# A change to a kernel

A Trainium2 kernel in raw Bass. Each change is traced through the code before it is run; then its result is given, and at the end why.

## The inputs

From the reference program:

~~~python
kernel_name = 'mk_metaformer_d2_conv_nchw1024_r4_f7f9a3'
~~~

The reference program's inputs, by name, type and shape:

~~~text
x: float32 [32, 256, 14, 14]
L0_conv_c1_centroids: float32 [64, 16, 4]
L0_conv_c1_lut: float32 [64, 16, 64]
L0_conv_c1_invt: float32 []
L0_conv_c2_centroids: float32 [64, 16, 9]
L0_conv_c2_lut: float32 [64, 16, 64]
L0_conv_c2_invt: float32 []
L0_conv_c3_centroids: float32 [16, 16, 4]
L0_conv_c3_lut: float32 [16, 16, 256]
L0_conv_c3_invt: float32 []
L0_conv_bn1_g: float32 [64]
L0_conv_bn1_b: float32 [64]
L0_conv_bn2_g: float32 [64]
L0_conv_bn2_b: float32 [64]
L0_conv_bn3_g: float32 [256]
L0_conv_bn3_b: float32 [256]
L0_ffn_router_w: float32 [32, 256]
L0_ffn_expert_weights: float32 [32, 256, 256]
L1_conv_W1: float32 [8, 16, 256]
L1_conv_b1: float32 [8, 16]
L1_conv_W2: float32 [8, 256, 16]
L1_conv_b2: float32 [8, 256]
L1_conv_Wg: float32 [8, 256]
L1_conv_bg: float32 [8]
L1_ffn_Wm: float32 [256, 256]
L1_ffn_bm: float32 [256]
L1_ffn_expert_emb: float32 [32, 16]
L1_ffn_W1: float32 [16, 32, 128]
L1_ffn_b1: float32 [16, 128]
L1_ffn_W2: float32 [16, 128, 32]
L1_ffn_b2: float32 [16, 32]
L1_ffn_Wo: float32 [256, 256]
L1_ffn_bo: float32 [256]
~~~

## The kernel

This version passes the check below. Parts that the changes do not touch are left out, as marked.

~~~python
from contextlib import ExitStack
import concourse.bass as bass
from concourse import mybir
F32 = mybir.dt.float32
F32R = mybir.dt.float32r
U32 = mybir.dt.uint32
ALU = mybir.AluOpType
ACT = mybir.ActivationFunctionType
AX = mybir.AxisListType
B, C, HH = 32, 256, 14
HW = HH * HH
IMGS = 2
CH = IMGS * HW
T = B // IMGS
SUB = 98
NSUB = CH // SUB
# ... lines 17 to 21 left out
NH, NE, HD, HID = 8, 16, 32, 128
NEG = -3.0e38
EPS_LN_C, EPS_LN_T = 1e-6, 1e-5
def wait(eng, sem, value):
    if not (isinstance(value, int) and value <= 0):
        eng.wait_ge(sem, value)
def staged(eng, front, back, count=T, slots=1, late=None):
# ... lines 29 to 46 left out
def build(nc, x, c1T, c2T, c3T, invts, lut1, lut2, lut3, bn1, bn2, bn3, routerT, w_moe,
          se_w1T, se_b1, se_w2T, se_b2, se_wgT, se_bg, wm, bm, emb, w1, b1, w2, b2, wo, bo, out):
    with ExitStack() as ctx:
        def sb(name, shape, dt=F32):
            return ctx.enter_context(nc.sbuf_tensor(name, shape, dt))
        def sem(name):
            return nc.alloc_semaphore(name=name)
# ... lines 54 to 122 left out
        s_zero, s_zf = sem("s_zero"), sem("s_zf")
# ... lines 124 to 126 left out
        s_const = sem("s_const")
        s_go = sem("s_go")
# ... lines 129 to 141 left out
        s_set = sem("s_set")
        s_iota = sem("s_iota")
        s_inv, s_cen = sem("s_inv"), [sem(f"s_cen{i}") for i in range(3)]
        s_lut = [sem(f"s_lut{i}") for i in range(3)]
# ... lines 146 to 245 left out
        class Centroids:
            def __init__(self, sb2, name, which, KP, blocks, per, groups, mask, bank):
# ... lines 248 to 258 left out
                self.small, self.w, self.cs, self.hi, self.ind = (sem(f"{name}_{x}") for x in ("small", "w", "cs", "hi", "ind"))
# ... lines 260 to 284 left out
            def indices(self, eng):
                ps = self.ps.rearrange("p (g c) -> p g c", g=self.groups)
                eng.wait_ge(self.cs, 1)
                eng.tensor_copy(self.c_hi, ps).then_inc(self.hi, 1)
                eng.wait_ge(self.hi, 1)
                eng.tensor_tensor(self.c_lo, ps, self.c_hi.bitcast(F32), ALU.subtract).then_inc(self.hi, 1)
                eng.scalar_tensor_tensor(out=self.c_tm, in0=self.c_hi.bitcast(F32), scalar=row16[:, 0:1],
                                         in1=b_sel[:, 0:self.groups], op0=ALU.mult, op1=ALU.add).then_inc(self.hi, 1)
                eng.wait_ge(self.hi, 3)
                eng.scalar_tensor_tensor(out=self.ind_w[:], in0=self.c_lo, scalar=row17[:, 0:1],
                                         in1=self.c_tm, op0=ALU.mult, op1=ALU.add).then_inc(self.ind, 1)
        class Norm:
            def __init__(self, name, eps, bank=None):
                self.eps = eps
                self.bank = psM[:] if bank is None else bank
                self.mean, self.dev, self.sqr, self.var, self.log, self.rstd, self.done = (
                    sem(f"{name}_{x}") for x in ("mean", "dev", "sqr", "var", "log", "rstd", "done"))
# ... lines 302 to 326 left out
        def bn_coefs(name, halves, P, gb):
            s = sem(f"{name}_bn")
# ... lines 329 to 353 left out
        def amm8(name, first, KP, which, lut_s, blocks, mask, Y, SR):
            per = 64 // blocks
            with phase() as c2:
# ... lines 357 to 378 left out
                S = {x: sem(f"{name}_{x}") for x in (
                    "wr", "one", "full", "frow", "xsum", "mean", "dev", "sqr", "sqs", "var", "ln", "rstd", "nrm", "vr", "nsc", "max",
                    "tr", "nmt", "sc", "exp", "z", "lz", "rec", "bc", "mul", "look", "lut", "out", "st")}
                ld = [sem(f"{name}_ld{u}") for u in range(3)]
# ... lines 383 to 691 left out
        def bn_pairs(name, gb):
            s = sem(f"{name}_bn")
# ... lines 694 to 724 left out
        s_pad0, s_pad, s_padst = sem("s_pad0"), sem("s_pad"), [sem(f"s_padst{q}") for q in range(PQ)]
# ... lines 726 to 748 left out
        with phase() as c2:
# ... lines 750 to 762 left out
            S = {x: sem(f"c_{x}") for x in (
# ... lines 764 to 837 left out
                                mm = eng.matmul(ps4[:, i, 0:HALF], b_sel[p:p + 32, 0], rzb[p:p + 32], start=True, stop=True)
                            mm.then_inc(S["bc"], 1)
                        if live(f):
                            wait(eng, S["max"], (f + 1) * NSUB)
                            for sub in range(NSUB):
                                mm = eng.transpose(psN[:, 0, sub * SUB:(sub + 1) * SUB], nm[:, sub], ident[0:SUB, 0:SUB])
                            mm.then_inc(S["tr"], 1)
                        if live(m):
                            wait(eng, S["exp"], m + 1)
                            wait(eng, S["max"], min(m + 2, T) * NSUB)
                            for i in range(4):
                                p = 32 * (2 * (i % 2) + i // 2)
                                mm = eng.matmul(psN[p:p + 32, 1, 0:HALF], z_sel[:, 2], exs[:, m % 2, i], start=True, stop=True,
                                                tile_position=(0, p))
                            mm.then_inc(S["z"], 1)
                @block.vector
                def _(eng):
                    def negmax(f, b):
                        wait(eng, S["nsc"], f * 2 + b + 1)
                        if b == 0:
                            wait(eng, S["tr"], f)
                        for h in range(2):
                            eng.tensor_reduce(nm[:, 2 * b + h, 64 * b:64 * b + 64].rearrange("p (j x) -> p j x", j=2)[:, :, 0:8],
                                              psN[0:SUB, b, h * 256:(h + 1) * 256].rearrange("p (j c k) -> p j c k", j=2, k=KC), AX.X,
                                              ALU.max, negate=True).then_inc(S["max"], 1)
                    def statistics(t):
                        wait(eng, S["out"], t + 1)
                        for o in range(2):
                            eng.bn_stats(stats[:, o, t], OUT[:, o, t])
                    K.scale(eng)
                    K.spread(eng)
                    eng.wait_ge(K.w, 2)
                    eng.tensor_copy(wb_r[:], wb.rearrange("p a k -> p (a k)")).then_inc(S["wr"], 1)
                    eng.tensor_copy(cb_r[:], cb.rearrange("p a k -> p (a k)")).then_inc(S["wr"], 1)
                    eng.wait_ge(S["one"], 2)
                    for s in range(T + 5):
                        f, l = s - 1, s - 3
                        if live(f):
                            negmax(f, 0)
                            negmax(f, 1)
                        if f == 0:
                            K.indices(eng)
                        if live(l):
                            wait(eng, S["bc"], l + 1)
                            wait(eng, S["lut"], l)
                            eng.tensor_tensor(at4[:], exs[:, l % 2], ps4[:, :, 0:HALF], ALU.mult).then_inc(S["mul"], 1)
                        if live(l - 2):
                            statistics(l - 2)
                @block.scalar
                def _(eng):
                    for s in range(T + 4):
                        n, f, m, l = s, s - 1, s - 2, s - 3
                        if live(m):
                            wait(eng, S["sc"], m + 1)
                            wait(eng, S["mul"], m - 1)
                            eng.activation(exs[:, m % 2], ps4[:, :, 0:HALF], ACT.Exp).then_inc(S["exp"], 1)
                        if live(n):
                            wait(eng, S["sc"], n - 2)
                            wait(eng, S["yr"], n - 2)
                            eng.activation(y[:, n % 3], YB[:, n], ACT.Relu, bias=bnb[:, 0:1], scale=bns[:, 0:1]).then_inc(S["y"], 1)
                        if live(l - 1):
                            wait(eng, S["lut"], l)
                            eng.activation(OUT[:, :, l - 1], psMO[:, :, 0:CH], ACT.Copy).then_inc(S["out"], 1)
                        if live(f):
                            wait(eng, S["tr"], f + 1)
                            eng.activation(nmT[:], psN[:, 0, 0:CH], ACT.Copy).then_inc(S["nmt"], 1)
                        if live(m):
                            wait(eng, S["z"], m + 1)
                            eng.activation(rzb[:], psN[:, 1, 0:HALF], ACT.Ln).then_inc(S["lz"], 1)
                            wait(eng, S["lz"], m + 1)
                            eng.activation(rzb[:], rzb[:], ACT.Exp, scale=-1.0).then_inc(S["rec"], 1)
# ... lines 909 to 915 stand in the diff
        q_wb = [sem(f"q_wb{a}") for a in range(3)]
        q_st = [sem(f"q_st{a}") for a in range(2)]
        w1_r = sb("w1_r", [128, NE, HID], F32R)
        b1_s = sb("b1_s", [HID, NE])
        b2_s = sb("b2_s", [128, 4])
        bo_s = sb("bo_s", [128, 2])
        foldm = sb("fold", [128, HD])
        rs16 = sb("rs16", [SUB, 6, NSUB * NH])
        rev16 = sb("rev16", [SUB, NE])
        rev_i = sb("rev_i", [SUB, NE], U32)
        wts = sb("wts", [128, CH])
        d_ctx = phase()
        def sbd(name, shape, dt=F32):
            return d_ctx.enter_context(nc.sbuf_tensor(name, shape, dt))
        w_moe_s = BIG
        SLOT = sbd("SLOT", [SUB, NT, 2], U32)
        P12 = sbd("P12", [SUB, NT, 2])
        EID = sbd("EID", [1, TILES], U32)
        GC = 2
        NGR = T // GC
        GS = GC * NSUB
        XB = 5
        r_ctx = ExitStack()
        def sbr(name, shape, dt=F32):
            return r_ctx.enter_context(nc.sbuf_tensor(name, shape, dt))
        router_s = sbr("router_s", [128, 2, E0])
        before = sbr("before", [SUB, SUB])
        before_r = sbr("before_r", [SUB, SUB], F32R)
        iota_i = sbr("iota_i", [SUB, E0 + TILES + 1], U32)
        rev = sbr("rev", [SUB, E0])
        tiles_f = sbr("tiles_f", [E0, TILES])
        expert_f = sbr("expert_f", [E0, 1])
        xnb = sbr("xnb", [SUB, XB, NSUB, C])
        dl = sbr("dl", [SUB, GS, E0])
        exa = sbr("exa", [SUB, GS, E0])
        am = sbr("am", [SUB, GS, E0])
        sc2 = sbr("sc2", [SUB, GS, E0])
        MK = sbr("MK", [SUB, 2, GS, E0])
        MS = sbr("MS", [SUB, GS, E0], F32R)
        MM = sbr("MM", [SUB, 2, GS, E0])
        mx = sbr("mx", [SUB, 6, GS])
        sl = sbr("sl", [SUB, 2, GS])
        rows_s = sbr("rows_s", [SUB, 2, E0])
        st = sbr("st", [E0, 2, 3])
        col = sbr("col", [E0, 8])
        vec = sbr("vec", [E0, 3])
        rhs_n = sbr("rhs_n", [E0, E0])
        rhs_v = sbr("rhs_v", [E0, 3, E0])
        owned = sbr("owned", [E0, TILES])
        pre = [at[:], rz[:]]
        psL, psP = psN[:, 0], psN[:, 1]
        tot_ps, nb_ps, rows_ps = psP[0:E0, 480:481], psP[0:E0, 481:482], psP[0:SUB, 288:288 + 2 * E0]
        D = {k: sem(f"d_{k}") for k in ("w", "set", "const", "pre", "relu", "x1", "mean", "dev", "sqr", "var", "log", "rstd", "nrm",
                                        "tr", "lgd", "ev", "dl", "exp", "top", "e2", "mask", "tot", "rank", "rhsn", "nb", "rhsv", "rows",
                                        "rowv", "slot", "own", "eid", "chain", "wm")}
        d_ld = [sem(f"d_ld{u}") for u in range(2)]
        d_sc = [sem(f"d_sc{b}") for b in range(XB)]
        def freed_by(e):
            last = 0
            for h in range(2):
                lo, hi = max(512 * e, T * CH * h), min(512 * e + 512, T * CH * (h + 1))
                if lo < hi:
                    last = max(last, (hi - 1 - T * CH * h) // CH + 1)
            return last
        def of_chunk(t):
            return V[:, :, t]
        with nc.Block() as block:
            @block.sync
            def _(eng):
                eng.dma_start(router_s[:], routerT.rearrange("(h p) e -> p h e", p=128)).then_inc(D["w"], 16)
                todo = sorted(range(E0), key=lambda e: (freed_by(e), e))
                def weights(chunks):
                    while todo and freed_by(todo[0]) <= chunks:
# ... lines 989 to 1000 left out
            def _(eng):
                eng.memset(before[:], 1.0).then_inc(D["set"], 1)
# ... lines 1003 to 1006 left out
                eng.memset(owned[:], 0.0).then_inc(D["set"], 1)
                eng.wait_ge(D["set"], 2)
                eng.affine_select(out=before[:], in_=before[:], compare_op=ALU.is_ge, fill=0.0, base=-1,
                                  pattern=[[1, SUB]], channel_multiplier=-1).then_inc(D["set"], 1)
# ... lines 1011 to 1013 left out
                eng.wait_ge(D["set"], 3)
# ... lines 1015 to 1272 left out
        X = {k: sem(f"x_{k}") for k in ("tr", "ev", "mm", "y")}
        x_ld = [sem(f"x_ld{u}") for u in range(2)]
        x_st = [sem(f"x_st{u}") for u in range(2)]
# ... lines 1276 to 1329 left out
        RT2 = 16
        EARLY = 2
# ... lines 1332 to 1338 left out
        def route_tile(r, i):
            if r < EARLY:
                return early_tile(2 + r % 2) if i == EXP else early[i]
            return rt[:, i + r % 2 if i == EXP else i]
        GATE_STORES = []
        for r in range(T):
            cuts = [r * CH] + [c for c in range(0, NTOK, UT) if r * CH < c < (r + 1) * CH] + [(r + 1) * CH]
            GATE_STORES.append([(a // UT, a % UT, a - r * CH, b - a) for a, b in zip(cuts, cuts[1:])])
        def stored_gates(r):
            return 16 * sum(len(s) for s in GATE_STORES[:r])
        def gates_ps(use):
            return ps4[:, 3, 64:64 + CH] if use < EARLY else psY[use % 2]
        def route(eng, r, steps):
# ... lines 1352 to 1355 left out
            for i in steps:
                if i == 0:
                    wait(eng, q_ex[r % 2], (r // 2 + 1) * 16)
                wait(eng, Q["rt"], r * RT2 + i)
# ... lines 1360 to 1366 left out
                    m = eng.tensor_tensor(L(EQ), L(EQ), revb, ALU.mult)
                if i in (4, 11):
                    m = eng.tensor_reduce(S_(2 if i == 4 else 3), L(EQ), AX.X, ALU.max)
                if i in (5, 12):
                    m = eng.tensor_tensor(L(M1 if i == 5 else M2), L(EQ), many(2 if i == 5 else 3), ALU.is_equal)
                if i == 6:
                    m = eng.reciprocal(S_(5), S_(4))
                if i == 7:
                    m = eng.scalar_tensor_tensor(out=L(L2), in0=L(M1), scalar=NEG, in1=L(EXP), op0=ALU.mult, op1=ALU.add)
                if i == 8:
                    m = eng.tensor_reduce(S_(1), L(L2), AX.X, ALU.max)
                if i == 13:
                    m = eng.tensor_tensor(L(M2), L(M1), L(M2), ALU.add)
                if i == 14:
                    m = eng.tensor_tensor(L(M2), L(EXP), L(M2), ALU.mult)
                if i == 15:
                    m = eng.tensor_tensor(L(M1), L(M2), many(5), ALU.mult)
                m.then_inc(Q["rt"], 1)
        def route_load(eng, r):
            wait(eng, Q["rt"], (r - 1) * RT2)
            eng.dma_start(route_tile(r, EXP).rearrange("p s e -> p (s e)"), ex_d.ap()[r]).then_inc(q_ex[r % 2], 16)
        def route_pe(eng, r, use):
            wait(eng, Q["rt"], (r + 1) * RT2)
            wait(eng, Q["got"], use if r < EARLY else use - 1)
            for s in range(NSUB):
                m = eng.transpose(gates_ps(use)[:, s * SUB:(s + 1) * SUB],
                                  route_tile(r, M1)[:, s * NH:(s + 1) * NH].rearrange("p h e -> p (h e)"), ident[0:SUB, 0:SUB])
            m.then_inc(Q["put"], 1)
        def route_copy(eng, r, use):
            wait(eng, Q["put"], use + 1)
            wait(eng, q_wst, stored_gates(r))
            eng.tensor_copy(wts[:], gates_ps(use)[:, 0:CH]).then_inc(Q["got"], 1)
        def route_store(eng, r, use):
            wait(eng, Q["got"], use + 1)
            for c, at_, off, n in GATE_STORES[r]:
                eng.dma_start(wt_d.ap()[c].rearrange("h e n -> (h e) n")[:, at_:at_ + n], wts[:, off:off + n]).then_inc(q_wst, 16)
        H = {k: sem(f"h_{k}") for k in ("w", "set", "scl", "w0", "y", "tr", "x2", "mean1", "dev1", "sq1", "var1", "log1", "rstd1", "n1",
                                        "ys", "gate", "max", "gexp", "hid", "div", "gtr", "gt", "bc", "mul", "w2", "sgx", "sig", "x3",
                                        "mean2", "dev2", "sq2", "var2", "log2", "rstd2", "n2", "lin", "hs", "hi", "lo", "lgd", "mx", "dl", "exp")}
        GB = 3
        h_g = [sem(f"h_g{b}") for b in range(GB)]
        f_hst = sem("f_hst")
        f_wst = [sem(f"f_wst{u}") for u in range(2)]
        hs_d = nc.dram_tensor("hs_d", [2, C, T * CH], F32)
        wt_d = nc.dram_tensor("wt_d", [-(-(T * CH) // 256), NH, NE, 256], F32)
        ex_d = nc.dram_tensor("ex_d", [T, SUB, NSUB * NH * NE], F32)
        HE = NH * NE
        SE_E = 8
        SC = sbd("SC", [128, T, 2, IMGS])
        gath = sbd("gath", [SUB, GB, NSUB * 2, C])
        yn = sbd("yn", [SUB, 2, NSUB, C])
        w1t = sbd("w1t", [128, 2, 128])
        wgt = sbd("wgt", [128, 2, SE_E])
        w2t = sbd("w2t", [128, C])
        b1t = sbd("b1t", [128, 1])
        b2t = sbd("b2t", [SE_E, C])
        bgt = sbd("bgt", [1, SE_E])
        gate = sbd("gate", [IMGS, 2, SE_E])
        gs = sbd("gs", [IMGS, 3])
        gT = sbd("gT", [SE_E, IMGS])
        hid = sbd("hid", [128, IMGS])
        sg = sbd("sg", [128, 2, IMGS])
        wm_s = sbd("wm_s", [128, 2, C])
        bm_s = sbd("bm_s", [128, 2])
        embd = sbd("embd", [128, 4, NE])
        dlf = sbd("dlf", [SUB, NSUB * NH, NE])
        exf = sbd("exf", [SUB, 2, NSUB * NH, NE])
        mxf = sbd("mxf", [SUB, NSUB * NH])
        hs = BIG[:, 2 * T * CH:2 * T * CH + 4 * CH].rearrange("p (u h c) -> p u h c", u=2, h=2)
        hs_r = xs.bitcast(F32R)
        sq2, rs2 = ex, at[:, 0]
# ... lines 1438 to 1445 stand in the diff
            return row.unsqueeze(1).to_broadcast([128, 2, CH])
        with nc.Block() as block:
            @block.sync
            def _(eng):
                for dst, src in ((w1t[:], se_w1T.rearrange("(h p) e -> p h e", p=128)), (wgt[:], se_wgT.rearrange("(h p) e -> p h e", p=128)),
                                 (w2t[:], se_w2T), (b1t[:], se_b1), (b2t[:], se_b2), (bgt[:], se_bg),
                                 (wm_s[:], wm.rearrange("(h p) e -> p h e", p=128)), (bm_s[:], bm)):
                    eng.dma_start(dst, src).then_inc(H["w"], 16)
                eng.wait_ge(H["set"], 1)
                for q in range(4):
                    eng.dma_start(embd[32 * q:32 * q + 32, q], emb).then_inc(H["w"], 16)
                for q in range(4):
                    eng.dma_start(w1_s[32 * q:32 * q + 32], w1).then_inc(Q["w"], 16)
                eng.dma_start(b1_s[:], b1).then_inc(Q["w"], 16)
                eng.dma_start(b2_s[:], b2).then_inc(Q["w"], 16)
                eng.dma_start(bo_s[:], bo).then_inc(Q["w"], 16)
                for c in range(T):
                    wait(eng, H["lo"], c + 1)
                    for i in range(2):
                        eng.dma_start(hs_d.ap()[i].rearrange("(h p) (t c) -> t p h c", h=2, t=T)[c], hs_r[:, i].bitcast(F32)).then_inc(f_hst, 16)
                    wait(eng, H["exp"], c + 1)
                    eng.dma_start(ex_d.ap()[c], exf[:, c % 2].rearrange("p s e -> p (s e)")).then_inc(f_wst[c % 2], 16)
                    if 2 <= c < 2 + EARLY:
# ... lines 1469 to 1481 stand in the diff
                eng.iota(rev_i[:], pattern=[[-1, NE]], base=NE, channel_multiplier=0).then_inc(Q["set"], 1)
                eng.wait_ge(Q["set"], 1)
                eng.tensor_copy(rev16[:], rev_i[:]).then_inc(Q["set"], 1)
                eng.memset(foldm[:], 0.0).then_inc(Q["set"], 1)
                for r in range(4):
                    eng.wait_ge(Q["set"], r + 3)
                    eng.affine_select(out=foldm[:], in_=foldm[:], compare_op=ALU.not_equal, fill=1.0,
                                      base=-32 * r, pattern=[[-1, HD]], channel_multiplier=1).then_inc(Q["set"], 1)
                def gather(c):
                    wait(eng, H["w0"], c - GB + 1)
                    wait(eng, H["y"], 2 * (c - GB + 1))
                    for s in range(NSUB):
                        for j in range(2):
                            eng.indirect_dma_start(gath[:, c % GB, 2 * s + j], None, yg_d.ap(),
                                                   bass.IndirectOffsetOnAxis(ap=SLOT[:, c * NSUB + s, j:j + 1], axis=0)).then_inc(h_g[c % GB], 16)
                def split(c):
                    wait(eng, H["hs"], c + 1)
                    wait(eng, f_hst, c * 32)
                    eng.tensor_copy(hs_r[:, 0], hs[:, c % 2]).then_inc(H["hi"], 1)
                    wait(eng, H["hi"], c + 1)
                    eng.tensor_tensor(hs_r[:, 1], hs[:, c % 2], hs_r[:, 0].bitcast(F32), ALU.subtract).then_inc(H["lo"], 1)
                LEAD = 8
                for c in range(T + LEAD):
                    if live(c):
                        gather(c)
                    if live(c - LEAD):
                        split(c - LEAD)
            @block.vector
            def _(eng):
                def weigh_second(c):
                    wait(eng, h_g[c % GB], (c // GB + 1) * 16 * NSUB * 2)
                    wait(eng, H["w0"], c + 1)
                    for s in range(NSUB):
                        m = eng.scalar_tensor_tensor(out=yn[:, c % 2, s], in0=gath[:, c % GB, 2 * s + 1],
                                                     scalar=P12[:, c * NSUB + s, 1:2], in1=yn[:, c % 2, s],
                                                     op0=ALU.mult, op1=ALU.add)
                        if s % 2 == 1:
                            m.then_inc(H["y"], 1)
                def add_experts(c):
                    wait(eng, H["tr"], c + 1)
                    eng.tensor_tensor(V[:, :, c], V[:, :, c], psN[:, :, 0:CH], ALU.add).then_inc(H["x2"], 1)
                def deviation_1(c):
                    wait(eng, H["mean1"], c + 1)
                    eng.tensor_tensor(OUT[:, :, c], V[:, :, c], both(psM[:, 0:CH]), ALU.subtract).then_inc(H["dev1"], 1)
                def normalise_1(c):
                    wait(eng, H["rstd1"], c + 1)
                    eng.tensor_tensor(OUT[:, :, c], OUT[:, :, c], both(rs[:]), ALU.mult).then_inc(H["n1"], 1)
                    wait(eng, H["n1"], c + 1)
                    eng.tensor_reduce(YS[:, c], OUT[:, :, c].rearrange("p h (b w) -> p h b w", b=IMGS), AX.X, ALU.add).then_inc(H["ys"], 1)
                def gate_max(c):
                    wait(eng, H["gate"], c + 1)
                    eng.tensor_reduce(gs[:, 0:1], gate_ps, AX.X, ALU.max, negate=True).then_inc(H["max"], 1)
                def gate_share(c):
                    wait(eng, H["gexp"], c + 1)
                    eng.reciprocal(gs[:, 2:3], gs[:, 1:2]).then_inc(H["div"], 1)
                    wait(eng, H["div"], 2 * c + 1)
                    eng.tensor_scalar(gate[:, 1], gate[:, 0], gs[:, 2:3], None, ALU.mult).then_inc(H["div"], 1)
                def gate_hidden(c):
                    wait(eng, H["bc"], c + 1)
                    wait(eng, H["hid"], c + 1)
                    eng.tensor_tensor(hid[:], hid[:], bc_ps, ALU.mult).then_inc(H["mul"], 1)
                def excite(c):
                    wait(eng, H["sgx"], c + 1)
                    eng.tensor_scalar(sg[:], sg[:], 1.0, None, ALU.add).then_inc(H["sig"], 1)
                    wait(eng, H["sig"], 2 * c + 1)
                    eng.reciprocal(SC[:, c], sg[:]).then_inc(H["sig"], 1)
                    wait(eng, H["sig"], 2 * c + 2)
                    for h in range(2):
                        for b in range(IMGS):
                            w_ = slice(b * HW, (b + 1) * HW)
# ... lines 1552 to 1572 left out
                for s in range(1, T + 7):
# ... lines 1574 to 1595 left out
                    if s == 3:
                        eng.wait_ge(Q["w"], 7 * 16)
                        eng.tensor_copy(w1_r[:], w1_s[:]).then_inc(Q["hi"], 1)
                    if s in (4, 5):
                        eng.wait_ge(Q["hi"], 1)
                        rows = slice(32 if s == 4 else 96, 64 if s == 4 else 128)
                        eng.tensor_tensor(w1_r[rows], w1_s[rows], w1_r[rows].bitcast(F32), ALU.subtract).then_inc(Q["hi"], 1)
                        eng.wait_ge(Q["set"], 2)
                    if s in EARLY_STEPS:
                        r, steps = EARLY_STEPS[s]
                        route(eng, r, steps)
                        if steps[-1] == RT2 - 1:
                            route_copy(eng, r, r)
            @block.scalar
            def _(eng):
# ... lines 1611 to 1650 left out
                def sigmoid_exp(c):
                    wait(eng, H["w2"], c + 1)
# ... lines 1653 to 1681 left out
            def _(eng):
# ... lines 1683 to 1729 left out
                def gate_out(c):
# ... lines 1731 to 1735 left out
                    m.then_inc(H["w2"], 1)
                def linear(c):
                    wait(eng, H["n2"], c + 1)
                    wait(eng, H["hs"], c)
                    for m_ in range(2):
                        for h in range(2):
                            m = eng.matmul(ps4[:, m_, 0:CH], wm_s[:, h, m_ * 128:(m_ + 1) * 128], vv[:, c % 2, h],
                                           start=(h == 0), stop=(h == 1))
                    m.then_inc(H["lin"], 1)
                def logits(c):
                    wait(eng, H["hs"], c + 1)
                    wait(eng, H["dl"], c)
                    for s in range(NSUB):
                        for m_ in range(2):
                            dst = psL[:, s * HE + m_ * 64:s * HE + m_ * 64 + 64]
                            m = eng.matmul(dst, hs[:, c % 2, m_, s * SUB:(s + 1) * SUB],
                                           embd[:].rearrange("p a e -> p (a e)"), start=True, stop=True)
                    m.then_inc(H["lgd"], 1)
                eng.wait_ge(H["w"], 16 * 12)
                eng.wait_ge(H["scl"], 1)
                for s in range(1, T + 7):
                    if live(s - 2):
                        mean_1(s - 2)
                    if live(s - 6):
                        linear(s - 6)
                    if live(s - 2):
                        wait(eng, H["dev1"], s - 1)
                    if live(s - 4):
                        gate_out(s - 4)
                    if live(s - 2):
                        variance_1(s - 2)
                    if live(s - 3):
                        gate_in(s - 3)
                    if live(s - 1):
                        turn(s - 1)
                    if live(s - 5):
                        variance_2(s - 5)
                    if live(s - 3):
                        gate_turn(s - 3)
                    if live(s - 6):
                        logits(s - 6)
                    if live(s - 3):
                        gate_spread(s - 3)
                    if live(s - 4):
                        mean_2(s - 4)
                    if s in EARLY_STEPS:
                        r, steps = EARLY_STEPS[s]
                        if steps[-1] == RT2 - 1:
                            route_pe(eng, r, r)
        d_ctx.close()
        BLK = 512
        UNITS = [(UT * (w // 2), UT, 4 * (w % 2), 4) for w in range(2 * (NTOK // UT))]
        UNITS.append((NTOK // UT * UT, NTOK % UT, 0, NH))
        NU = len(UNITS)
        NG = 4 * NU
        NB = 2
        PARTS = [(c * UT, min(UT, NTOK - c * UT)) for c in range(-(-NTOK // UT))]
        hid = BIG[:, 0:16 * BLK].rearrange("p (m c) -> p m c", m=8)
        gacc = BIG[:, 16 * BLK:20 * BLK].rearrange("p (a c) -> p a c", a=2)
        gsum = BIG[:, 20 * BLK:24 * BLK].rearrange("p (a c) -> p a c", a=2)
        wb = BIG[:, 24 * BLK:30 * BLK].rearrange("p (a c) -> p a c", a=3)
        fin = BIG[:, 30 * BLK:30 * BLK + 2 * UT].rearrange("p (a c) -> p a c", a=2)
        comb = ex[:].rearrange("p h c -> p (h c)")[:, 0:2 * UT].rearrange("p (a c) -> p a c", a=2)
        w2_s = sb("w2_s", [HID, NE, HD])
        wo_s = sb("wo_s", [128, 2, C])
        x_r = sb("x_r", [128, 2, NB * BLK], F32R)
        ps_ctx.close()
        psA = [ctx.enter_context(nc.psum_tensor(f"psA{a}", [128, NB * BLK], F32)) for a in range(3)]
        psY = [ctx.enter_context(nc.psum_tensor(f"psY{a}", [128, BLK], F32)) for a in range(2)]
        rt = sb("rt", [SUB, 6, NSUB * NH, NE])
        FOLD = {4 * w + 6: w for w in range(NU)}
        LAST = {8 * c + 11 + m_: (c, m_) for c in range(len(PARTS) - 1) for m_ in range(2)}
# ... lines 1808 to 1820 stand in the diff
        EXTRAS, EXTRA_USE, BLOCK_USE, uses = {}, {}, {}, EARLY
        for k in range(SLOTS):
            EXTRAS[k] = [kind for kind, table in (("last", LAST), ("route", ROUTE), ("fold", FOLD)) if k in table]
            for kind in EXTRAS[k]:
                EXTRA_USE[kind, k] = uses
                uses += 1
# ... lines 1827 to 1832 stand in the diff
        for tok, n in PARTS:
            cuts = [tok] + [c for c in range(0, NTOK, HW) if tok < c < tok + n] + [tok + n]
            STORES.append([(a // HW, a % HW, a - tok, b - a) for a, b in zip(cuts, cuts[1:])])
        def stored(c):
            return 16 * sum(len(s) for s in STORES[:c])
        def tokens(c):
            tok, n = PARTS[c]
            return V[:].rearrange("p h t c -> p h (t c)")[:, :, tok:tok + n]
        def heads_load(eng, w):
            wait(eng, Q["mm1"], 16 * (w - 1))
            tok, n, head, heads = UNITS[w]
            for r in range(4):
                eng.dma_start(x_r[32 * r:32 * r + 32, w % 2, 0:heads * n].bitcast(F32).rearrange("p (q c) -> p q c", q=heads),
                              hs_d.ap()[r // 2, 32 * head:32 * (head + heads), tok:tok + n].rearrange(
                                  "(q p) c -> p q c", q=heads)).then_inc(q_stk[w % 2], 16)
        def gates_load(eng, g):
            wait(eng, Q["got"], done_group(g - 3))
            tok, n, head, heads = UNITS[g // 4]
            for e in range(4):
                src = wt_d.ap()[tok // UT, head:head + heads, g % 4 * 4 + e, 0:n]
                eng.dma_start(wb[32 * e:32 * e + 32, g % 3].rearrange("p (q c) -> p q c", q=heads),
                              src.partition_broadcast(32)).then_inc(q_wb[g % 3], 16)
        with nc.Block() as block:
# ... lines 1856 to 1862 stand in the diff
                for k in range(SLOTS):
                    if k % 4 == 0 and k // 4 + 1 < NU:
                        heads_load(eng, k // 4 + 1)
                    for r in LOADS.get(k, ()):
                        route_load(eng, r)
                    if k in ROUTE:
                        route_store(eng, ROUTE[k], EXTRA_USE["route", k])
                    if k + 2 < NG:
                        wait(eng, q_wst, stored_gates(sum(need <= k + 2 for need in NEEDED)))
                        gates_load(eng, k + 2)
                    if k in LAST:
                        c, m_ = LAST[k]
                        wait(eng, Q["got"], EXTRA_USE["last", k] + 1)
                        for image, at_, off, n in STORES[c]:
                            eng.dma_start(out[image, m_ * 128:(m_ + 1) * 128, at_:at_ + n],
                                          fin[:, m_, off:off + n]).then_inc(q_st[m_], 16)
                for m_ in range(2):
                    eng.wait_ge(q_st[m_], stored(len(PARTS)))
            @block.gpsimd
            def _(eng):
                for w in range(NU):
                    for g in range(1, 4):
                        a = 3 * w + g - 1
                        wait(eng, Q["got"], done_group(4 * w + g))
                        wait(eng, Q["acc"], a)
                        eng.tensor_tensor(gacc[:, w % 2], gacc[:, w % 2], gsum[:, a % 2], ALU.add).then_inc(Q["acc"], 1)
            @block.tensor
            def _(eng):
                def first(m):
                    w = m // 16
                    if m % 16 == 0:
                        wait(eng, q_stk[w % 2], (w // 2 + 1) * 64)
                    wait(eng, Q["gel"], m - 2)
                    for b in range(NB):
                        mm = eng.matmul(psA[m % 3][:, b * BLK:(b + 1) * BLK], w1_r[:, m % 16],
                                        x_r[:, w % 2, b * BLK:(b + 1) * BLK], start=True, stop=True)
                    mm.then_inc(Q["mm1"], 1)
                def second(g, b):
                    use = BLOCK_USE[g, b]
                    wait(eng, Q["gel"], 4 * g + 4)
                    wait(eng, Q["got"], use - 1)
                    for e in range(4):
                        mm = eng.matmul(psY[use % 2][32 * e:32 * e + 32, :], w2_s[:, g % 4 * 4 + e],
                                        hid[:, (4 * g + e) % 8, b * BLK:(b + 1) * BLK], start=True, stop=True,
                                        tile_position=(0, 32 * e))
                    mm.then_inc(Q["put"], 1)
                def fold(w, use):
                    tok, n, head, heads = UNITS[w]
                    wait(eng, Q["acc"], 3 * w + 3)
                    wait(eng, Q["got"], use - 1)
                    for q in range(heads):
                        mm = eng.matmul(psY[use % 2][q % 4 * 32:q % 4 * 32 + 32, q // 4 * n:(q // 4 + 1) * n], foldm[:],
                                        gacc[:, w % 2, q * n:(q + 1) * n], start=True, stop=True,
                                        tile_position=(0, q % 4 * 32))
                    mm.then_inc(Q["put"], 1)
                def last(c, m_, use):
                    n = PARTS[c][1]
                    wait(eng, Q["got"], max(use - 1, EXTRA_USE["fold", 4 * min(2 * c + 1, NU - 1) + 6] + 1))
                    for h in range(2):
                        mm = eng.matmul(psY[use % 2][:, 0:n], wo_s[:, h, m_ * 128:(m_ + 1) * 128], comb[:, h, 0:n],
                                        start=(h == 0), stop=(h == 1))
# ... lines 1924 to 1930 stand in the diff
                        if e == 0 and "last" in EXTRAS[k]:
                            last(*LAST[k], EXTRA_USE["last", k])
                        if e == 0 and "route" in EXTRAS[k]:
                            route_pe(eng, ROUTE[k], EXTRA_USE["route", k])
# ... lines 1935 to 1941 stand in the diff
                eng.preload_act_table_set("gelu_and_others")
                for m in range(4 * NG):
                    if m % 4 == 0:
                        wait(eng, Q["put"], done_group(m // 4 - 2))
                    wait(eng, Q["mm1"], m + 1)
                    eng.activation(hid[:, m % 8], psA[m % 3][:], ACT.Gelu,
                                   bias=b1_s[:, m % 16:m % 16 + 1]).then_inc(Q["gel"], 1)
            @block.vector
            def _(eng):
                def weigh(g, b):
                    use = BLOCK_USE[g, b]
                    w = g // 4
                    if b == 0:
                        wait(eng, q_wb[g % 3], (g // 3 + 1) * 64)
                    if g % 4 == 0:
                        dst = gacc[:, w % 2, b * BLK:(b + 1) * BLK]
                        if b == 0 and w > 1:
                            wait(eng, Q["put"], EXTRA_USE["fold", 4 * w - 2] + 1)
                    else:
                        a = 3 * w + g % 4 - 1
                        dst = gsum[:, a % 2, b * BLK:(b + 1) * BLK]
                        if b == 0:
                            wait(eng, Q["acc"], a - 1)
                    wait(eng, Q["put"], use + 1)
                    eng.scalar_tensor_tensor(out=dst, in0=psY[use % 2][:], scalar=b2_s[:, g % 4:g % 4 + 1],
                                             in1=wb[:, g % 3, b * BLK:(b + 1) * BLK], op0=ALU.add,
                                             op1=ALU.mult).then_inc(Q["got"], 1)
                def combine(w, use):
                    tok, n, head, heads = UNITS[w]
                    wait(eng, Q["put"], use + 1)
                    dst = comb[:, 0:2, 0:n] if heads == NH else comb[:, w % 2, 0:n]
                    src = psY[use % 2][:, 0:2 * n].rearrange("p (a c) -> p a c", a=2) if heads == NH else psY[use % 2][:, 0:n]
                    eng.tensor_copy(dst, src).then_inc(Q["got"], 1)
                def finish(c, m_, use):
                    n = PARTS[c][1]
                    wait(eng, Q["put"], use + 1)
                    wait(eng, q_st[m_], stored(c))
                    eng.scalar_tensor_tensor(out=fin[:, m_, 0:n], in0=psY[use % 2][:, 0:n], scalar=bo_s[:, m_:m_ + 1],
                                             in1=tokens(c)[:, m_], op0=ALU.add, op1=ALU.add).then_inc(Q["got"], 1)
                for k in range(SLOTS):
                    if "last" in EXTRAS[k]:
                        finish(*LAST[k], EXTRA_USE["last", k])
                    if "route" in EXTRAS[k]:
                        route_copy(eng, ROUTE[k], EXTRA_USE["route", k])
                    if "fold" in EXTRAS[k]:
                        combine(FOLD[k], EXTRA_USE["fold", k])
                    for b in range(NB if 0 < k <= NG else 0):
                        weigh(k - 1, b)
                    for r, i in STEPS.get(k, ()):
                        route(eng, r, (i,))
def arrays(i):
    import numpy as np
    a = {k: np.asarray(v) for k, v in i.items()}
    ac = np.ascontiguousarray
    r = {}
    r["x"] = a["x"].reshape(B, C, HW)
    r["c1T"] = ac(a["L0_conv_c1_centroids"].transpose(0, 2, 1)).reshape(C, KC)
    r["c2T"] = ac(a["L0_conv_c2_centroids"].reshape(8, 8, KC, 9).transpose(1, 3, 0, 2)).reshape(72, 8, KC)
    r["c3T"] = ac(a["L0_conv_c3_centroids"].transpose(0, 2, 1)).reshape(WID, KC)
    r["invts"] = np.stack([a[f"L0_conv_c{n}_invt"].reshape(()) for n in (1, 2, 3)]).reshape(1, 3)
    r["lut1"] = a["L0_conv_c1_lut"].reshape(-1, WID)
    r["lut2"] = a["L0_conv_c2_lut"].reshape(-1, WID)
    r["lut3"] = a["L0_conv_c3_lut"].reshape(-1, C)
    for n in (1, 2, 3):
        r[f"bn{n}"] = np.stack([a[f"L0_conv_bn{n}_g"], a[f"L0_conv_bn{n}_b"]], 1)
    r["routerT"] = ac(a["L0_ffn_router_w"].T)
    r["w_moe"] = a["L0_ffn_expert_weights"]
    r["se_w1T"] = ac(a["L1_conv_W1"].reshape(128, C).T)
    r["se_b1"] = a["L1_conv_b1"].reshape(128, 1)
    r["se_w2T"] = ac(a["L1_conv_W2"].transpose(0, 2, 1)).reshape(128, C)
# ... lines 2012 to 2019 left out
    r["w2"] = ac(a["L1_ffn_W2"].transpose(1, 0, 2))
    r["b2"] = ac(a["L1_ffn_b2"].reshape(4, 4 * HD).T)
    r["wo"] = a["L1_ffn_Wo"]
    r["bo"] = ac(a["L1_ffn_bo"].reshape(2, 128).T)
    return r
def kernel(**inputs):
# ... lines 2026 to 2031 left out
    args = [nc.dram_tensor(k, v.shape, _mybir.dt.from_np(v.dtype), kind="ExternalInput").ap() for k, v in ins.items()]
    args.append(nc.dram_tensor("out", (B, C, HW), _mybir.dt.float32, kind="ExternalOutput").ap())
# ... lines 2034 to 2036 left out
~~~

## The check

Each version is built for the chip and then run in the instruction-level simulator with its race detector on. The run must end, and the outputs must be finite and agree with the reference within bounds. A version can fail by a data race, a semaphore race, a deadlock, NaN or inf, wrong values, a read of memory that it has not written, or a refusal by the build. The simulator fills memory that was never written with NaN and refuses most reads of bytes that still belong to an earlier tile.

## Change 1, to the kernel above

~~~diff
--- before.py
+++ after.py
@@ -909,7 +909,7 @@
         bn_coefs("c", 2, 128, gb3)
         NT = T * NSUB
         yg_d = nc.dram_tensor("yg_d", [TILES * ROWS, C], F32)
-        Q = {k: sem(f"q_{k}") for k in ("w", "wo", "set", "hi", "mm1", "gel", "put", "got", "acc", "rt")}
+        Q = {k: sem(f"q_{k}") for k in ("w", "w2", "wo", "set", "hi", "mm1", "gel", "put", "got", "acc", "rt")}
         q_wst = sem("q_wst")
         q_ex = [sem(f"q_ex{a}") for a in range(2)]
         q_stk = [sem(f"q_stk{a}") for a in range(2)]
@@ -1438,8 +1438,7 @@
         psL, psE = ps4[0:SUB, 2], ps4[:, 3]
         gate_ps, hid_ps, gt_ps, bc_ps = psE[0:IMGS, 0:SE_E], psE[:, 16:16 + IMGS], psE[0:SE_E, 32:32 + IMGS], psE[:, 48:48 + IMGS]
         sg_ps = psM[:, 448:448 + 2 * IMGS]
-        EARLY_STEPS = {T - 1: (0, range(0, 2)), T: (0, range(2, 4)), T + 1: (0, range(4, 8)), T + 2: (0, range(8, 12)),
-                       T + 3: (0, range(12, 16)), T + 4: (1, range(0, 5)), T + 5: (1, range(5, 10)), T + 6: (1, range(10, 16))}
+        EARLY_STEPS = {9 + r * 6 + i // 3: (r, range(i, min(i + 3, RT2))) for r in range(EARLY) for i in range(0, RT2, 3)}
         def live(c):
             return 0 <= c < T
         def both(row):
@@ -1469,13 +1468,13 @@
                         eng.wait_ge(f_wst[c % 2], 16)
                         eng.wait_ge(Q["hi"], 3)
                         eng.dma_start(route_tile(c - 2, EXP).rearrange("p s e -> p (s e)"), ex_d.ap()[c - 2]).then_inc(q_ex[c % 2], 16)
-                    if c == T - 1:
-                        route_store(eng, 0, 0)
+                    if c in (9, 15):
+                        r = c // 15
+                        wait(eng, q_wst, stored_gates(r))
+                        route_store(eng, r, r)
                 eng.wait_ge(f_hst, T * 32)
                 for u in range(2):
                     eng.wait_ge(f_wst[u], T // 2 * 16)
-                eng.wait_ge(q_wst, stored_gates(1))
-                route_store(eng, 1, 1)
             @block.gpsimd
             def _(eng):
                 eng.memset(embd[:], 0.0).then_inc(H["set"], 1)
@@ -1808,13 +1807,15 @@
         LAST.update({4 * NU + 3 + m_: (len(PARTS) - 1, m_) for m_ in range(2)})
         NEEDED = [8 * ((CH * r) // UT) for r in range(T)]
         ROUTE, STEPS, LOADS = {}, {}, {}
-        PACE = 12
+        PACE = 11
         over = 4 * NU
         for r in reversed(range(EARLY, T)):
             over = min(over, NEEDED[r] - 6)
+            while over + 2 in FOLD or over + 2 in LAST:
+                over -= 1
             ROUTE[over + 2] = r
             over -= PACE
-            LOADS[over - 2] = [r]
+            LOADS.setdefault(max(0, over - 2), []).append(r)
             for i in range(RT2):
                 STEPS.setdefault(over + i * PACE // RT2, []).append((r, i))
         SLOTS = 4 * NU + 5
@@ -1827,6 +1828,8 @@
             for b in range(NB if 0 < k <= NG else 0):
                 BLOCK_USE[k - 1, b] = uses
                 uses += 1
+        def apart(k):
+            return not EXTRAS[k] or (EXTRAS[k] == ["fold"] and k + 1 not in LAST)
         def done_group(g):
             return BLOCK_USE[g, NB - 1] + 1 if g >= 0 else 0
         STORES = []
@@ -1856,7 +1859,7 @@
             @block.sync
             def _(eng):
                 heads_load(eng, 0)
-                eng.dma_start(w2_s[:], w2).then_inc(Q["wo"], 16)
+                eng.dma_start(w2_s[:], w2).then_inc(Q["w2"], 16)
                 gates_load(eng, 0)
                 gates_load(eng, 1)
                 eng.dma_start(wo_s[:], wo.rearrange("(h p) e -> p h e", p=128)).then_inc(Q["wo"], 16)
@@ -1924,7 +1927,9 @@
                     mm.then_inc(Q["put"], 1)
                 for k in range(SLOTS):
                     if k == 1:
-                        eng.wait_ge(Q["wo"], 32)
+                        eng.wait_ge(Q["w2"], 16)
+                    if k == min(LAST):
+                        eng.wait_ge(Q["wo"], 16)
                     for e in range(4):
                         if k < NG:
                             first(4 * k + e)
@@ -1935,7 +1940,7 @@
                         if e == 2 and "fold" in EXTRAS[k]:
                             fold(FOLD[k], EXTRA_USE["fold", k])
                         for b in range(NB if 0 < k <= NG else 0):
-                            if e == (2 + b if EXTRAS[k] in ([], ["fold"]) else 2):
+                            if e == (2 + b if apart(k) else 2):
                                 second(k - 1, b)
             @block.scalar
             def _(eng):
~~~

### Trace

1. The hunks, in order.
 - 909: `Q` gains a semaphore `w2`.
 - 1438: `EARLY_STEPS` is rebuilt. It governs `route`, `route_copy` and `route_pe`, the early tiles, and `ps4[:, 3, 64:456]`.
 - 1469: gate stores for r = 0, 1 move to c = 9 and 15; the wait on `q_wst` and the store after the loop go.
 - 1808: `PACE` becomes 11, `over` steps down past `FOLD` and `LAST` slots, and `LOADS` is clamped at 0 and appended to.
 - 1827: new `apart`.
 - 1856: the `w2_s` load counts on `Q["w2"]`.
 - 1924: PE waits for `w2` at k = 1 and for `wo` at `min(LAST)`.
 - 1935: `second` uses `apart`.

2. Constants: T = 16, CH = 392, NSUB = 4. NTOK is taken as 6272 and UT as 256, from `wt_d`'s shape. So NU = 49, NG = 196, SLOTS = 201. `FOLD` holds 6, 10, ..., 198; `LAST` holds 11, 12, 19, 20, ..., 195, 196, 199, 200.

3. `w2` and `wo`. The old wait of 32 was for two DMAs of 16. Now `w2_s` adds 16 to `w2` and `wo_s` adds 16 to `wo`. `second` first reads `w2_s` at k = 1, after `eng.wait_ge(Q["w2"], 16)`. `last` first reads `wo_s` at k = 11 = min(LAST), after the `wo` wait. Each semaphore has one printed DMA, so each wait means landed data, and no remaining wait asks for 32. The semaphore count rises by one; the Trainium skill gives 256 per core, and the total cannot be formed because many allocations are left out.

4. The ROUTE table by hand. NEEDED for r = 2..15: 24, 32, 48, 56, 72, 80, 96, 104, 120, 128, 144, 152, 168, 176.
 - r = 15: over = 170; 172 and 171 are in LAST, 170 is in FOLD, so over = 167, ROUTE[169], steps from 156, LOADS[154].
 - r = 14: 156 gives 158 in FOLD, so ROUTE[157], steps from 144, LOADS[142].
 - r = 13: ROUTE[145], steps from 132. The spacing stays 12 down to r = 3: ROUTE[25], steps from 12, LOADS[10].
 - r = 2: ROUTE[13], steps from 0, LOADS[max(0, -2)] = LOADS[0].
 Offsets `i * 11 // 16` run 0 to 10, so r = 2 covers slots 0..10 and r = 3 covers 12..22. No two rounds share a slot, and `wait(eng, Q["rt"], r * RT2 + i)` sees rising values.

5. Can slot 0 hang? Vector step (2, 0) waits for `q_ex[0]` = 32: 16 from r = 0 and 16 from r = 2. Sync at slot 0 issues `heads_load(1)` (mm1 >= 0), then `route_load(2)` (rt >= 16, already 32). Neither needs a vector result of this block. At other rounds sync at slot k finishes after `got` of group k-1, which is vector slot k; the load is two slots before the first step. No cycle.

6. Does round r+1 overwrite M1 before PE turns it? M1 is first written in a printed step at i = 5, offset 3: for r = 15 slot 159, while r = 14 has ROUTE[157]. At 157 `route_copy` on the vector waits for `put` before those steps. For r = 3 step 5 is slot 15, after ROUTE[13] of r = 2. Steps 0 to 3 are partly left out; the old spacing had the same start at ROUTE - 2, while the new start is ROUTE - 1. With i = 0..2 now able to fall at or before the ROUTE slot, they wait only on `rt`; printed uses of M1 begin at step 5. Closed for printed lines.

7. Gate data in time? Sync at k waits for stored_gates of every need <= k+2. r = 15 is needed at k = 174 and stored at 169; r = 2 at 22 and 13; r = 3 at 30 and 25. Store r is issued only after `route_copy` saw `stored_gates(r)`, so increments of round r cannot satisfy the wait for earlier rounds. `gates_load(0)` and `(1)` have no `q_wst` wait of their own, but sync at c = 15 waited for `stored_gates(1)`, and chunk 0 covers `wt_d[0]`. Closed.

8. `apart`. Uses are numbered last, route, fold, blocks; PE emits last and route at e = 0, fold at e = 2, then blocks at 2 and 2+b or both at 2. A fold slot before a LAST slot, such as 10, now emits both blocks at e = 2. `second` waits for `gel` 4g+4 with g = k-1 and earlier `got`, none of which needs `first(4k+3)`. The order of uses holds.

9. EARLY_STEPS: r = 0 has keys 9..14, r = 1 has 15..20, three steps each, the last `range(15, 16)`. All lie below T + 7 = 23. `route_copy(0)` is at s = 14, `route_copy(1)` at 20.
 Loads: at s = 9 step 0 needs `q_ex[0]` = 16, sent at sync c = 2 after H exp = 3. `logits(2)` is PE s = 8, and the vector loop's bound puts its share at s = 8 or 9, ahead of `route` in the body as far as the lines show. The lines at 1574 to 1595 are left out. `Q["hi"]` reaches 3 at s = 5.

10. Stores: sync at c = 9 has passed exp = 10 (`logits(9)` at s = 15), later than `got` = 1 at s = 14. At c = 15 exp = 16 comes after s = 20. `route_copy(1)` at s = 20 waits for store 0, issued about s = 15 or 16. No cycle. Store 1 may still run at the block's end, as before; `wts` comes from `sb`, and `route_copy(2)` waits for `stored_gates(2)`.

11. PSUM bank of `ps4[:, 3]`. Formerly `route_pe(0)` came at s = 19, after all gate work there. Now it comes at s = 14, with `gate_ps`, `hid_ps`, `gt_ps` and `bc_ps` at columns 0 to 49 alive. The Trainium skill states that two engines on one bank and quadrant collide even at disjoint columns. Does one overlap?
 - PE at s = 14 has issued `gate_in(11)`, `gate_turn(11)` and `gate_spread(11)` before the transposes. The spread follows the gate chain, so exp and the gT copy are past, if the left-out waits say what their names say. `route_pe` also waits for `rt` = 16, at the end of vector s = 14.
 - If `gate_hidden(11)` is in vector s = 14, it precedes that. If it is in s = 15, it follows `route_copy(0)`, which waits for `put`. Columns 48 and 49 keep their data, as `first_mm` clears bits only.
 - `route_copy(0)` reads the bank; PE's next write there is `gate_in(12)`, after `wait(eng, H["dev1"], 14)`. `deviation_1(13)` needs `mean_1(13)` from PE s = 15, so the vector can issue it only after `route_copy(0)`; ScalarE/VectorE queues are strict FIFO. PE writes in between, mean_1 to psM and linear to ps4 0 and 1, are other banks.
 - The scalar read of `hid_ps(11)` is in left-out lines; it is ordered if it precedes the gT copy or if `gate_hidden(11)` is at s = 14.

12. Early tiles: EXP is loaded after `Q["hi"]` = 3. The definition of `early` is left out, so whether EQ, M1, M2 and L2 lie in memory still used at s = 9..14 cannot be settled. r = 1 step 5 at s = 16 follows `route_copy(0)` at 14.

13. Weighing: tables, waits and stores all close. The riskiest new access is `route_pe(0)` in bank 3 at s = 14; `wait(eng, H["dev1"], s - 1)` on PE and the `put` wait in `route_copy` close what is printed. What remains open is a race in left-out lines: the early tiles or a scalar read. The forecast is a pass, with a data race as the main alternative.

Verdict before the run: it passes the check (chance of passing: 69 in 100).

### Result

The version passed the check. It also gave the right result on a Trainium2 chip.

## Why change 1 passed

A near version deadlocked:

~~~text
DeadlockException: Deadlock detected!
simulate(): machine quiescent with 28 timeline(s) still parked — deadlock:
  Core 0: DVE waits for an instruction of its own.
  The program has branches, so an instruction said to be still to come may never run.
  Core 0: DVE is stuck at I-21941 (TensorTensor, kernel.py:1365): q_rt (Sem132) is 32 and must be >= 34. DVE I-21941 (TensorTensor, kernel.py:1365) would add 1, but DVE is stuc
~~~

From that version to this one:

~~~diff
--- before.py
+++ after.py
@@ -1808,5 +1808,5 @@
         NEEDED = [8 * ((CH * r) // UT) for r in range(T)]
         ROUTE, STEPS, LOADS = {}, {}, {}
-        PACE = 12
+        PACE = 11
         over = 4 * NU
         for r in reversed(range(EARLY, T)):
@@ -1816,5 +1816,5 @@
             ROUTE[over + 2] = r
             over -= PACE
-            LOADS[over - 2] = [r]
+            LOADS.setdefault(max(0, over - 2), []).append(r)
             for i in range(RT2):
                 STEPS.setdefault(over + i * PACE // RT2, []).append((r, i))
~~~

The easiest break is the start of the schedule table in the last block, which is built backwards from r = 15. The new `while over + 2 in FOLD or over + 2 in LAST` moves r = 15 from 170 to 167.

With `PACE = 12` every later round kept that loss of 3. Round 2 then had `ROUTE[13]`, but `over` ended at 11 - 12 = -1. Its steps 0 and 1 went into `STEPS[-1]` and its load into `LOADS[-3]`. The loops are `for k in range(SLOTS)`, so negative keys are never issued. Step 2 fell on slot 0 and executed `wait(eng, Q["rt"], r * RT2 + i)`, that is 34, with 32 steps done by rounds 0 and 1. The message says exactly this: q_rt is 32 and must be >= 34, at a TensorTensor on DVE.

`PACE = 11` ends `over` at 0, so round 2 runs its steps in slots 0 to 10. `over - 2` would still be -2. `max(0, over - 2)` puts that load in slot 0, where sync issues it before that slot's `gates_load` and the vector's step 0 waits for it. The rule comes from the code: every load and step must have a key inside `range(SLOTS)`.

Before the change `over` ran from 170 to 2, so `PACE = 12` was safe.

The trace in hindsight. The forecast was right. Step 4 decided it, by running `over` down to r = 2: "steps from 0, LOADS[max(0, -2)] = LOADS[0]". Step 5 showed that slot 0 cannot hang. The recount gives the same slots: 169, 157, 145 and on to 25 and 13. Step 6 has one false clause: it says that steps 0 to 2 "wait only on `rt`", but `if i == 0:` also waits on `q_ex`. Its "now able" is loose too, since with the old table steps 0 to 3 already fell at or before the ROUTE slot. Nothing in the forecast turns on either. 

Step 13 named bank 3 at s = 14 as the riskiest access; the near run shows that the slot table was a real edge too. Steps 6, 9, 11 and 12 rested partly on left-out lines. The pass settles, for the simulator, that those lines hold no race or deadlock that it detects. On the chip, only the right result reported there is known.

To carry over. When a schedule table is built backwards with a new downward adjustment, run the counter to its last round and check that every load and step key stays within the slots the loops visit.
